# A change to a kernel

A Trainium2 kernel in Tile for eight cores. Each change is traced through the code before it is run; then its result is given, and at the end why.

## The reference

~~~python
import numpy as np
import jax
import jax.numpy as jnp
def _softmax(x, axis=-1):
    return jax.nn.softmax(x, axis=axis)
def _gelu(x):
    return jax.nn.gelu(x, approximate=True)
def _silu(x):
    return jax.nn.silu(x)
def _sigmoid(x):
    return jax.nn.sigmoid(x)
def _layernorm(x, axis=-1, eps=1e-05):
    m = jnp.mean(x, axis=axis, keepdims=True)
    v = jnp.var(x, axis=axis, keepdims=True)
    return (x - m) / jnp.sqrt(v + eps)
def _scatter_add(tgt, idx, src, axis=0):
    return tgt.at[idx].add(src)
def _segment_sum(src, seg, n):
    return jax.ops.segment_sum(src, seg, n)
kernel_name = 'mk_macaron_d1_jaxref_r4_2dcbd9'
def setup_float32(seed: int=0):
    np.random.seed(seed)
    _w = jnp.asarray
    def _L0_attn_setup():
        import jax, jax.numpy as jnp
        import numpy as np
        B, S, E, H, KVH = (2, 256, 512, 16, 4)
        D = E // H
        RATIO = H // KVH
        NEG = -1e+30
        EPS = 1e-08
        LAM_INIT = 0.8 - 0.6 * float(np.exp(-0.3 * 0))
        def _rope(t):
            d2 = t.shape[-1]
            theta = 1.0 / 10000.0 ** (jnp.arange(0, d2, 2, dtype=jnp.float32) / d2)
            ang = jnp.arange(t.shape[1], dtype=jnp.float32)[:, None] * theta[None, :]
            cos = jnp.cos(ang)[None, :, None, :]
            sin = jnp.sin(ang)[None, :, None, :]
            tr = t.reshape(*t.shape[:-1], d2 // 2, 2)
            re, im = (tr[..., 0], tr[..., 1])
            out = jnp.stack([re * cos - im * sin, re * sin + im * cos], axis=-1)
            return out.reshape(t.shape)
        key = jax.random.key(0)
        ks = jax.random.split(key, 10)
        sc = 0.02
        return {'x': jax.random.normal(ks[0], (B, S, E), jnp.float32), 'Wq': jax.random.normal(ks[1], (E, 2 * H * D), jnp.float32) * sc, 'Wk': jax.random.normal(ks[2], (E, 2 * KVH * D), jnp.float32) * sc, 'Wv': jax.random.normal(ks[3], (E, KVH * D), jnp.float32) * sc, 'Wo': jax.random.normal(ks[4], (E, E), jnp.float32) * sc, 'lq1': jax.random.normal(ks[5], (H, D), jnp.float32) * 0.1, 'lq2': jax.random.normal(ks[6], (H, D), jnp.float32) * 0.1, 'lk1': jax.random.normal(ks[7], (H, D), jnp.float32) * 0.1, 'lk2': jax.random.normal(ks[8], (H, D), jnp.float32) * 0.1, 'rms_w': jnp.ones((D,), jnp.float32)}
    _L0_attn_in = _L0_attn_setup()
    def _L0_ffn_setup():
        import jax, jax.numpy as jnp
        import numpy as np
        NUM_EXPERTS = 16
        C = 1.0
        key = jax.random.key(0)
        k1, k2, k3 = jax.random.split(key, 3)
        b, s, h = (4, 512, 512)
        return {'x': jax.random.normal(k1, (b, s, h), dtype=jnp.float32), 'router_w': jax.random.normal(k2, (h, NUM_EXPERTS), dtype=jnp.float32) * 0.02, 'router_b': jnp.zeros((NUM_EXPERTS,), dtype=jnp.float32), 'expert_w': jax.random.normal(k3, (h, h), dtype=jnp.float32) * 0.02, 'expert_b': jnp.zeros((h,), dtype=jnp.float32)}
    _L0_ffn_in = _L0_ffn_setup()
    _d = {'L0_attn_x': _L0_attn_in['x'], 'L0_attn_Wq': _L0_attn_in['Wq'], 'L0_attn_Wk': _L0_attn_in['Wk'], 'L0_attn_Wv': _L0_attn_in['Wv'], 'L0_attn_Wo': _L0_attn_in['Wo'], 'L0_attn_lq1': _L0_attn_in['lq1'], 'L0_attn_lq2': _L0_attn_in['lq2'], 'L0_attn_lk1': _L0_attn_in['lk1'], 'L0_attn_lk2': _L0_attn_in['lk2'], 'L0_attn_rms_w': _L0_attn_in['rms_w'], 'L0_ffn_router_w': _L0_ffn_in['router_w'], 'L0_ffn_router_b': _L0_ffn_in['router_b'], 'L0_ffn_expert_w': _L0_ffn_in['expert_w'], 'L0_ffn_expert_b': _L0_ffn_in['expert_b']}
    _x0 = _d['L0_attn_x']
    _d['L0_attn_x'] = jax.random.normal(jax.random.fold_in(jax.random.key(0), 1), (8, 512, 512), dtype=_x0.dtype)
    del _x0
    return _d
def reference_float32(L0_attn_x, L0_attn_Wq, L0_attn_Wk, L0_attn_Wv, L0_attn_Wo, L0_attn_lq1, L0_attn_lq2, L0_attn_lk1, L0_attn_lk2, L0_attn_rms_w, L0_ffn_router_w, L0_ffn_router_b, L0_ffn_expert_w, L0_ffn_expert_b):
    def _L0_attn_ref(x, Wq, Wk, Wv, Wo, lq1, lq2, lk1, lk2, rms_w):
        import jax, jax.numpy as jnp
        import numpy as np
        B, S, E, H, KVH = (2, 256, 512, 16, 4)
        D = E // H
        RATIO = H // KVH
        NEG = -1e+30
        EPS = 1e-08
        LAM_INIT = 0.8 - 0.6 * float(np.exp(-0.3 * 0))
        def _rope(t):
            d2 = t.shape[-1]
            theta = 1.0 / 10000.0 ** (jnp.arange(0, d2, 2, dtype=jnp.float32) / d2)
            ang = jnp.arange(t.shape[1], dtype=jnp.float32)[:, None] * theta[None, :]
            cos = jnp.cos(ang)[None, :, None, :]
            sin = jnp.sin(ang)[None, :, None, :]
            tr = t.reshape(*t.shape[:-1], d2 // 2, 2)
            re, im = (tr[..., 0], tr[..., 1])
            out = jnp.stack([re * cos - im * sin, re * sin + im * cos], axis=-1)
            return out.reshape(t.shape)
        b, s, _ = x.shape
        q = (x @ Wq).reshape(b, s, H, 2 * D)
        k = (x @ Wk).reshape(b, s, KVH, 2 * D)
        v = (x @ Wv).reshape(b, s, KVH, D)
        q = _rope(q)
        k = _rope(k)
        k = jnp.repeat(k, RATIO, axis=2)
        v = jnp.repeat(v, RATIO, axis=2)
        qd = q.reshape(b, s, H, 2, D)
        kd = k.reshape(b, s, H, 2, D)
        energy = jnp.einsum('bqhad,bkhad->bahqk', qd, kd)
        causal = jnp.triu(jnp.ones((s, s), dtype=bool), 1)
        energy = jnp.where(causal, NEG, energy)
        scores = jax.nn.softmax(energy / np.sqrt(D), axis=-1)
        lam = (jnp.exp(jnp.sum(lq1 * lk1, -1)) - jnp.exp(jnp.sum(lq2 * lk2, -1)) + LAM_INIT)[None, :, None, None]
        diff = scores[:, 0] - lam * scores[:, 1]
        diff = jnp.where(causal, NEG, diff)
        diff = jax.nn.softmax(diff, axis=-1)
        att = jnp.einsum('bhqv,bvhd->bqhd', diff, v)
        att = att * jax.lax.rsqrt(jnp.mean(att * att, axis=-1, keepdims=True) + EPS) * rms_w
        att = att * (1.0 - LAM_INIT)
        return att.reshape(b, s, E) @ Wo
    def _L0_ffn_ref(x, router_w, router_b, expert_w, expert_b):
        import jax, jax.numpy as jnp
        import numpy as np
        NUM_EXPERTS = 16
        C = 1.0
        b, s, h = x.shape
        bs = b * s
        k = min(int(bs * C / NUM_EXPERTS), bs)
        xf = x.reshape(bs, h)
        logits = xf @ router_w + router_b
        S = jax.nn.softmax(logits, axis=-1)
        G, idx = jax.lax.top_k(S.T, k)
        tokens = xf[idx]
        out = jnp.einsum('ekh,hd->ekd', tokens, expert_w) + expert_b
        weighted = G[..., None] * out
        y = jnp.zeros((bs, h), dtype=x.dtype).at[idx.reshape(-1)].add(weighted.reshape(-1, h))
        return y.reshape(b, s, h)
    x = L0_attn_x
    x = x + 0.5 * _L0_ffn_ref(_layernorm(x, axis=-1), L0_ffn_router_w, L0_ffn_router_b, L0_ffn_expert_w, L0_ffn_expert_b)
    x = x + _L0_attn_ref(_layernorm(x, axis=-1), L0_attn_Wq, L0_attn_Wk, L0_attn_Wv, L0_attn_Wo, L0_attn_lq1, L0_attn_lq2, L0_attn_lk1, L0_attn_lk2, L0_attn_rms_w)
    x = x + 0.5 * _L0_ffn_ref(_layernorm(x, axis=-1), L0_ffn_router_w, L0_ffn_router_b, L0_ffn_expert_w, L0_ffn_expert_b)
    return x
_drawn_inputs = setup_float32
def setup_float32(seed=0):
    import zlib
    import numpy as np
    out = dict(_drawn_inputs(seed))
    spreads = {'L0_attn_rms_w': (1.0, 0.2), 'L0_ffn_router_b': (0.0, 0.8), 'L0_ffn_expert_b': (0.0, 0.1)}
    factors = {'L0_attn_Wq': 8.0,
     'L0_attn_Wk': 8.0,
     'L0_attn_lq1': 8.0,
     'L0_attn_lq2': 8.0,
     'L0_attn_lk1': 8.0,
     'L0_attn_lk2': 8.0}
    for name, (base, spread) in spreads.items():
        noise = np.random.default_rng([zlib.crc32(name.encode()), seed]).standard_normal(out[name].shape)
        drawn = base * np.exp(spread * noise) if base else spread * noise
        out[name] = jnp.asarray(drawn.astype(out[name].dtype))
    for name, factor in factors.items():
        out[name] = (out[name] * factor).astype(out[name].dtype)
    return out
def setup_inputs():
    return {k: jnp.asarray(v).astype(jnp.bfloat16) for k, v in setup_float32(0).items()}
def reference(**inputs):
    out = reference_float32(**{k: v.astype(jnp.float32) for k, v in inputs.items()})
    return jax.tree.map(lambda v: v.astype(jnp.bfloat16), out)
~~~

## The kernel

This version passes the check below. Parts that the changes do not touch are left out, as marked.

~~~python
import contextlib
import numpy as np
import ml_dtypes
import concourse.tile as tile
import concourse.bass as bass
from concourse import mybir
F32 = mybir.dt.float32
F16 = mybir.dt.float16
BF16 = mybir.dt.bfloat16
I32 = mybir.dt.int32
ALU = mybir.AluOpType
ACTF = mybir.ActivationFunctionType
AX = mybir.AxisListType
B, S, E, H, KVH, D = 8, 512, 512, 16, 4, 32
NE = 16
LAM_INIT = 0.8 - 0.6 * float(np.exp(-0.3 * 0))
NEG = -1e30
RG = [list(range(8))]
def input_shard_spec():
    return {"L0_attn_x": (("core_a", "core_b", "hbm"), None, None)}
def _consts():
    p = np.arange(128)
    ident = np.eye(128, dtype=np.float32)
    sel32 = (p[:, None] % 32 == p[None, :] % 32).astype(np.float32)
    m32 = np.where(np.arange(32)[None, :] > (p[:, None] % 32), NEG, 0.0).astype(np.float32)
    ones = np.ones((128, 128), np.float32)
    mk = np.zeros((128, 4, 128), np.float32)
# ... lines 28 to 33 left out
    for scale in (1.0,):
# ... lines 35 to 61 left out
    m32f = m32
# ... lines 63 to 68 left out
def kernel(tc, ins, outs):
# ... lines 70 to 79 left out
    with contextlib.ExitStack() as es:
        P1 = es.enter_context(tc.sbuf_pool(name="persist", bufs=1))
        W = es.enter_context(tc.sbuf_pool(name="work", bufs=2))
        WE = es.enter_context(tc.sbuf_pool(name="workee", bufs=3))
        W4 = es.enter_context(tc.sbuf_pool(name="work4", bufs=4))
        PE_ = es.enter_context(tc.psum_pool(name="pse", bufs=4))
        PD = es.enter_context(tc.psum_pool(name="psd", bufs=2))
        PM = es.enter_context(tc.psum_pool(name="psm", bufs=1))
        cb = P1.tile([128, cb_np.shape[1]], BF16, name="cb")
        nc.sync.dma_start(out=cb[:], in_=cb_d[:])
        x_sb = P1.tile([128, 4, 512], BF16, name="x_sb")
        for t in range(4):
            (nc.scalar if t % 2 else nc.sync).dma_start(out=x_sb[:, t, :], in_=x_in[0][128 * t:128 * t + 128, :])
        rw = P1.tile([128, 4, 16], BF16, name="rw")
        nc.scalar.dma_start(out=rw[:], in_=ins["L0_ffn_router_w"].rearrange("(c p) n -> p c n", p=128))
        rb = P1.tile([1, 16], BF16, name="rb")
        nc.scalar.dma_start(out=rb[:], in_=ins["L0_ffn_router_b"].rearrange("(o n) -> o n", o=1))
        cf = P1.tile([128, cf_np.shape[1]], F32, name="cf")
        nc.sync.dma_start(out=cf[:], in_=cf_d[:])
        be = P1.tile([1, 512], BF16, name="be")
        nc.scalar.dma_start(out=be[:], in_=ins["L0_ffn_expert_b"].rearrange("(o n) -> o n", o=1))
        We = P1.tile([128, 4, 512], BF16, name="We")
        nc.sync.dma_start(out=We[:], in_=ins["L0_ffn_expert_w"].rearrange("(c p) n -> p c n", p=128))
        ci = P1.tile([128, 8], I32, name="ci")
        nc.scalar.dma_start(out=ci[:], in_=ci_d[:])
        c16 = P1.tile([128, 16], F16, name="c16")
        nc.scalar.dma_start(out=c16[:], in_=c16_d[:])
        lq = P1.tile([16, 4, 32], BF16, name="lq")
        for i, nm in enumerate(["lq1", "lk1", "lq2", "lk2"]):
            nc.scalar.dma_start(out=lq[:, i, :], in_=ins["L0_attn_" + nm][:, :])
        Wk = P1.tile([128, 4, 256], BF16, name="Wk")
        nc.sync.dma_start(out=Wk[:], in_=ins["L0_attn_Wk"].rearrange("(c p) n -> p c n", p=128))
        Wq = P1.tile([128, 4, 1024], BF16, name="Wq")
        nc.sync.dma_start(out=Wq[:], in_=ins["L0_attn_Wq"].rearrange("(c p) n -> p c n", p=128))
        Wv = P1.tile([128, 4, 128], BF16, name="Wv")
        nc.sync.dma_start(out=Wv[:], in_=ins["L0_attn_Wv"].rearrange("(c p) n -> p c n", p=128))
        rope = P1.tile([128, 4, 512], F32, name="rope")
        nc.sync.dma_start(out=rope[:], in_=rope_d[:].rearrange("p (a n) -> p a n", a=4))
        Wo = P1.tile([128, 4, 512], BF16, name="Wo")
        rmsw = P1.tile([128, 1], BF16, name="rmsw")
# ... lines 120 to 123 left out
        ident = cb[:, 0:128]
        ones = cb[:, 128:256]
        sel32 = cb[:, 256:384]
        m32 = cb[:, 384:416]
        mk = cb[:, 416:928].rearrange("p (j k) -> p j k", j=4)
# ... lines 129 to 135 left out
        m32f = cf[:, 662:694]
        mhalf = cf[:, 694:758]
        state = {}
        def weight_prep():
            csr_ps = PM.tile([128, 16], F32, name="csr_ps", tag="mm")
            for c in range(4):
                nc.tensor.matmul(csr_ps[:], ones, rw[:, c, :], start=(c == 0), stop=(c == 3))
            rb_ps = PM.tile([128, 16], F32, name="rb_ps", tag="mm")
            nc.tensor.matmul(rb_ps[:], ones[0:1, :], rb[:], start=True, stop=True)
            csr = P1.tile([128, 16], F32, name="csr")
            nc.vector.tensor_scalar(out=csr[:], in0=csr_ps[:], scalar1=-1.0, scalar2=None, op0=ALU.mult)
            rbb = P1.tile([128, 16], F32, name="rbb")
            nc.vector.tensor_copy(rbb[:], rb_ps[:])
            state["csr"], state["rbb"] = csr, rbb
        def weight_prep2():
            ce_ps = PM.tile([128, 512], F32, name="ce_ps", tag="mm")
            for c in range(4):
                nc.tensor.matmul(ce_ps[:], ones, We[:, c, :], start=(c == 0), stop=(c == 3))
            Wec = P1.tile([128, 4, 512], BF16, name="Wec")
            for c in range(4):
                nc.vector.scalar_tensor_tensor(out=Wec[:, c, :], in0=ce_ps[:], scalar=-1.0 / 512, in1=We[:, c, :], op0=ALU.mult, op1=ALU.add)
            be_ps = PM.tile([128, 512], F32, name="be_ps", tag="mm")
            nc.tensor.matmul(be_ps[:], ones[0:1, :], be[:], start=True, stop=True)
            beh = P1.tile([128, 512], F32, name="beh")
            nc.scalar.mul(beh[:], be_ps[:], 0.5)
            state["Wec"], state["beh"] = Wec, beh
        def attn_prep():
            Wqp = P1.tile([128, 4, 2, 2, 4, 128], BF16, name="Wqp", tag="big")
            Wkp = P1.tile([128, 4, 2, 2, 128], BF16, name="Wkp")
# ... lines 165 to 176 left out
            ropek = P1.tile([128, 4, 512], F32, name="ropek")
            for i in range(4):
                nc.gpsimd.tensor_scalar(out=ropek[:, i, :], in0=rope[:, i, :], scalar1=float(1.0 / np.sqrt(D)), scalar2=None, op0=ALU.mult)
            rmsws = P1.tile([128, 1], F32, name="rmsws")
            nc.gpsimd.tensor_scalar(out=rmsws[:], in0=rmsw[:], scalar1=float(1.0 - LAM_INIT), scalar2=None, op0=ALU.mult)
            lp = W.tile([16, 2, 32], F32, name="lp")
            nc.gpsimd.tensor_mul(lp[:, 0, :], lq[:, 0, :], lq[:, 1, :])
            nc.gpsimd.tensor_mul(lp[:, 1, :], lq[:, 2, :], lq[:, 3, :])
            ls = W.tile([16, 2], F32, name="ls")
            nc.vector.tensor_reduce(out=ls[:], in_=lp[:], axis=AX.X, op=ALU.add)
            le = W.tile([16, 2], F32, name="le")
            nc.scalar.activation(le[:], ls[:], ACTF.Exp)
            lamh = W.tile([16, 1], F32, name="lamh")
            nc.vector.scalar_tensor_tensor(out=lamh[:], in0=le[:, 0:1], scalar=LAM_INIT, in1=le[:, 1:2], op0=ALU.add, op1=ALU.subtract)
            lamr = W.tile([16, 4], F32, name="lamr")
            nc.vector.tensor_scalar(out=lamr[:], in0=lamoh[0:16, :], scalar1=lamh[:], scalar2=None, op0=ALU.mult)
            lam_ps = PM.tile([128, 4], F32, name="lam_ps", tag="mm")
            nc.tensor.matmul(lam_ps[:], lamsel[0:16, :], lamr[:], start=True, stop=True)
            lam = P1.tile([128, 4], F32, name="lam")
            nc.vector.tensor_copy(lam[:], lam_ps[:])
            lamc = P1.tile([128, 4, 2], F32, name="lamc")
# ... lines 198 to 200 left out
            vt = P1.tile([128, 4, 4, 33], BF16, name="vt")
            nc.gpsimd.memset(vt[:], 1.0)
            kz = P1.tile([128, 4, 2, 512], BF16, name="kz")
# ... lines 204 to 206 left out
        def stats(tag):
            st = P1.tile([128, 4, 6], F32, name="st" + tag)
            mv = P1.tile([128, 4, 2], F32, name="mv" + tag)
            ve = P1.tile([128, 4], F32, name="ve" + tag)
            rstd = P1.tile([128, 4], F32, name="rstd" + tag)
            def f(t, src):
                nc.vector.bn_stats(st[:, t, :], src)
                nc.vector.bn_aggr(mv[:, t, :], st[:, t, :])
                nc.gpsimd.tensor_scalar(out=ve[:, t:t + 1], in0=mv[:, t, 1:2], scalar1=1e-5, scalar2=None, op0=ALU.add)
                nc.gpsimd.tensor_tensor(out=rstd[:, t:t + 1], in0=ve[:, t:t + 1], in1=mhalf[:, 0:1], op=ALU.pow)
            return f, mv, rstd
        def transpose_tile(sb, dst, t, eng):
            tp = PM.tile([128, 4, 128], BF16, name="tp", tag="mm")
            for c in range(4):
                nc.tensor.transpose(tp[:, c, :], sb[:, c * 128:(c + 1) * 128], ident)
            if eng is nc.scalar:
                eng.copy(dst[:, :, t * 128:(t + 1) * 128], tp[:])
            else:
                eng.tensor_copy(dst[:, :, t * 128:(t + 1) * 128], tp[:])
        class FFN:
            def __init__(self, tag):
                self.tag = tag
                self.sf, self.mv, self.rstd = stats(tag)
                self.hiT = P1.tile([128, 4, 512], BF16, name="hiT" + tag, tag="hiT")
                self.loT = P1.tile([128, 4, 512], BF16, name="loT" + tag, tag="We") if tag == "f2" else None
                self.Sx = P1.tile([128, 4, 16], F32, name="Sx" + tag)
                self.ST = P1.tile([16, 512], F32, name="ST" + tag, tag="ST")
                self.y = P1.tile([128, 4, 512], F32, name="y" + tag, tag="y")
                self.rh = P1.tile([128, 4], F32, name="rh" + tag)
            def pre(self, *args):
                for _ in self.pre_steps(*args):
                    pass
            def pre_steps(self, t, src, hi, lo, eng):
                transpose_tile(hi, self.hiT, t, eng)
                yield
                if lo is not None:
                    transpose_tile(lo, self.loT, t, eng)
                yield
                self.sf(t, src)
                yield
                lg = PM.tile([128, 16], F32, name="lg", tag="mm")
                Ts = [self.hiT] + ([self.loT] if lo is not None else [])
                for i, T in enumerate(Ts):
                    for c in range(4):
                        nc.tensor.matmul(lg[:], T[:, c, t * 128:(t + 1) * 128], rw[:, c, :], start=(i == 0 and c == 0), stop=(i == len(Ts) - 1 and c == 3))
                yield
                l1 = W.tile([128, 16], F32, name="l1")
                nc.vector.scalar_tensor_tensor(out=l1[:], in0=state["csr"][:], scalar=self.mv[:, t, 0:1], in1=lg[:], op0=ALU.mult, op1=ALU.add)
                l2 = W.tile([128, 16], F32, name="l2")
                nc.vector.scalar_tensor_tensor(out=l2[:], in0=l1[:], scalar=self.rstd[:, t:t + 1], in1=state["rbb"][:], op0=ALU.mult, op1=ALU.add)
                yield
                mx = W.tile([128, 1], F32, name="lmx")
                nc.vector.tensor_reduce(out=mx[:], in_=l2[:], axis=AX.X, op=ALU.max, negate=True)
                ex = W.tile([128, 16], F32, name="lexp")
                sm = W.tile([128, 1], F32, name="lsm")
                nc.scalar.activation(ex[:], l2[:], ACTF.Exp, bias=mx[:], scale=1.0, accum_out=sm[:])
                yield
                rs = W.tile([128, 1], F32, name="lrs")
                nc.vector.reciprocal(rs[:], sm[:])
                nc.vector.tensor_scalar(out=self.Sx[:, t, :], in0=ex[:], scalar1=rs[:], scalar2=None, op0=ALU.mult)
                yield
                stp = PM.tile([16, 128], F32, name="stp", tag="mm")
                nc.tensor.transpose(stp[:], self.Sx[:, t, :], identf)
                yield
                nc.vector.tensor_copy(self.ST[:, t * 128:(t + 1) * 128], stp[:])
            def expert(self, t):
                nc.gpsimd.tensor_scalar(out=self.rh[:, t:t + 1], in0=self.rstd[:, t:t + 1], scalar1=0.5, scalar2=None, op0=ALU.mult)
                u = PM.tile([128, 512], F32, name="u", tag="mm")
                for c in range(4):
                    nc.tensor.matmul(u[:], self.hiT[:, c, t * 128:(t + 1) * 128], state["Wec"][:, c, :], start=(c == 0), stop=(c == 3))
                nc.scalar.activation(self.y[:, t, :], u[:], ACTF.Copy, scale=self.rh[:, t:t + 1])
                nc.gpsimd.tensor_tensor(out=self.y[:, t, :], in0=self.y[:, t, :], in1=state["beh"][:], op=ALU.add)
            def exchange(self):
                self.recv = P1.tile([16, 512], F32, name="recv" + self.tag, tag="recv")
                with tc.collective(replica_groups=RG, shared_outs=[self.recv[:]], sems=1) as cc:
                    (sem,) = cc.sems
                    inc = cc.remote_dma_broadcast_einops(self.recv[:], self.ST[:], remote_sem=sem, rearrange="R (S e) t -> S (R e) t")
                    cc.wait_inc(sem, inc, acquire=[self.recv[:]])
            def select(self):
                tag, recv = self.tag, self.recv
                vps = [PE_.tile([128, 512], F32, name="vps%d" % i, tag="en")[:] for i in range(2)]
                for r2 in range(2):
                    nc.tensor.matmul(vps[r2], selr[0:16, r2 * 128:(r2 + 1) * 128], recv[:], start=True, stop=True)
                vals_t = P1.tile([128, 1024], F32, name="vals" + tag, tag="vals")
# ... lines 291 to 293 left out
                NR = 7
                lo_i = P1.tile([128, NR + 1], I32, name="lo_i" + tag)
                thr_i = P1.tile([128, NR], I32, name="thr_i" + tag)
                bs_i = P1.tile([128, NR], I32, name="bs_i" + tag)
                nc.vector.memset(lo_i[:, 0:1], 0)
                for r in range(NR):
                    s = 26 - 4 * r
                    th = ci[:, 0:1] if r == 0 else thr_i[:, r:r + 1]
                    junk = P1.tile([128, 1024], BF16, name="junk")
                    cnt = W.tile([128, 1], F16, name="cnt")
# ... lines 304 to 307 left out
                    tot = PM.tile([128, 16], F32, name="tot", tag="mm")
# ... lines 309 to 311 left out
                    j2 = W.tile([128, 16], F32, name="j2")
                    idx = W.tile([128, 1], F32, name="idx")
# ... lines 314 to 321 left out
                tsel = W.tile([128, 2], F32, name="tsel")
                nc.vector.tensor_scalar(out=tsel[:], in0=ohe, scalar1=lo_i[:, NR:NR + 1].bitcast(F32), scalar2=None, op0=ALU.mult)
                tps = PM.tile([128, 2], F32, name="tps", tag="mm")
                nc.tensor.matmul(tps[:], pick, tsel[:], start=True, stop=True)
                tmine = P1.tile([128, 2], F32, name="tmine" + tag)
                nc.vector.tensor_copy(tmine[:], tps[:])
                tall = P1.tile([128, 8, 2], F32, name="tall" + tag)
# ... lines 329 to 332 left out
                ge = W.tile([128, 4, 16], F32, name="ge")
# ... lines 334 to 336 left out
                self.w = P1.tile([128, 4], F32, name="w" + tag)
# ... lines 338 to 348 left out
        x1 = P1.tile([128, 4, 512], F32, name="x1")
        sfa, mva, rstda = stats("at")
        xT = P1.tile([128, 4, 512], BF16, name="xT", tag="hiT")
        for t in range(4):
            nc.vector.scalar_tensor_tensor(out=x1[:, t, :], in0=f1.y[:, t, :], scalar=f1.w[:, t:t + 1], in1=x_sb[:, t, :], op0=ALU.mult, op1=ALU.add)
            sfa(t, x1[:, t, :])
            xn = W.tile([128, 512], BF16, name="xn")
            nc.vector.tensor_scalar(out=xn[:], in0=x1[:, t, :], scalar1=mva[:, t, 0:1], scalar2=rstda[:, t:t + 1], op0=ALU.subtract, op1=ALU.mult)
            transpose_tile(xn, xT, t, nc.scalar)
        qT = P1.tile([128, 2, 16, 4, 32], BF16, name="qT")
        kT = P1.tile([128, 2, 512], BF16, name="kT", tag="recv")
        kz = state["kz"]
        vt, Wqp, Wkp, lam = state["vt"], state["Wqp"], state["Wkp"], state["lam"]
        def proj(lhs, a, tab, dst):
            ps, sw = [PE_.tile([128, 512], F32, name="pj%d" % i, tag="en")[:] for i in range(2)]
            for c in range(4):
                nc.tensor.matmul(ps, lhs(c, 0), xT[:, c, :], start=(c == 0), stop=(c == 3))
            for c in range(4):
                nc.tensor.matmul(sw, lhs(c, 1), xT[:, c, :], start=(c == 0), stop=(c == 3))
            t1 = W.tile([128, 512], F32, name="t1")
            t2 = W.tile([128, 512], F32, name="t2")
            nc.vector.tensor_tensor(out=t1[:], in0=ps, in1=tab[:, 2 * a, :], op=ALU.mult)
            nc.vector.tensor_tensor(out=t2[:], in0=sw, in1=tab[:, 2 * a + 1, :], op=ALU.mult)
            nc.gpsimd.tensor_tensor(out=dst, in0=t1[:].rearrange("p (j q) -> p j q", q=32), in1=t2[:].rearrange("p (j q) -> p j q", q=32), op=ALU.add)
# ... lines 373 to 379 left out
        for t in range(4):
            ps = PM.tile([128, 128], F32, name="pv", tag="mm")
# ... lines 382 to 384 left out
        x2 = P1.tile([128, 4, 512], F32, name="x2", tag="Wq")
        att = P1.tile([128, 16, 4, 33], F32, name="att", tag="ropek")
        Zall = P1.tile([128, 16, 4, 2], F32, name="Zall")
        lamc = state["lamc"]
        f2 = FFN("f2")
        J = {}
        def s1(j, g):
            n = 32 * (j + 1)
            if g == 0:
                J[j] = dict(nmx=W4.tile([128, 4, 2], F32, name="nmx"), ee=WE.tile([128, 4, 2, 512], BF16, name="ee"))
            d = J[j]
            ee = d["ee"]
            if g == 0 and n % 128:
                nc.gpsimd.memset(ee[:, :, 0, n:128 * ((n + 127) // 128)], 0.0)
            en = []
            for a in range(2):
                e = PE_.tile([128, 512], F32, name="en", tag="en")
                nc.tensor.matmul(e[:, 0:n], qT[:, a, j, :, :].rearrange("p h q -> p (h q)"), kz[:, g, a, 0:n], start=True, stop=False)
                nc.tensor.matmul(e[:, n - 32:n], ident, m32, start=False, stop=True)
                en.append(e)
            for a, m in ((0, min(n, 64)), (1, n)):
                nc.vector.tensor_reduce(out=d["nmx"][:, g, a:a + 1], in_=en[a][:, 0:m], axis=AX.X, op=ALU.max, negate=True)
            for a in range(2):
                nc.scalar.activation(ee[:, g, a, 0:n], en[a][:, 0:n], ACTF.Exp, bias=d["nmx"][:, g, a:a + 1], scale=1.0, accum_out=Zall[:, j, g, a:a + 1])
        def small(j):
            d = J[j]
            ee = d["ee"]
            d["rz"] = rz = W4.tile([128, 4, 2], F32, name="rz")
            nc.vector.reciprocal(rz[:], Zall[:, j, :, :])
            nc.vector.tensor_tensor(out=rz[:], in0=lamc[:], in1=rz[:], op=ALU.mult)
            es = W.tile([128, 4, 2, 32], F32, name="es")
            nc.gpsimd.tensor_tensor(out=es[:], in0=ee[:, :, :, 0:32], in1=rz[:].unsqueeze(3).broadcast_to([128, 4, 2, 32]), op=ALU.mult)
            d["dg"] = dg = W4.tile([128, 4, 128], BF16, name="dg")
            for g in range(4):
                (nc.vector if g % 2 == 0 else nc.gpsimd).tensor_scalar(out=dg[:, g, :], in0=ident, scalar1=rz[:, g, 0:1], scalar2=None, op0=ALU.mult)
            d["ds"] = ds = W4.tile([128, 4, 32], F32, name="ds")
            nc.gpsimd.tensor_tensor(out=ds[:], in0=es[:, :, 0, :], in1=es[:, :, 1, :], op=ALU.add)
            if j == 0:
                nc.gpsimd.tensor_tensor(out=ds[:], in0=ds[:], in1=m32f.unsqueeze(1).broadcast_to([128, 4, 32]), op=ALU.add)
        def small2(j):
            d = J[j]
            rz = d["rz"]
            d["nM"] = nM = W4.tile([128, 4], F32, name="nM")
            nc.vector.tensor_reduce(out=nM[:], in_=d["ds"][:], axis=AX.X, op=ALU.max, negate=True)
            nc.vector.scalar_tensor_tensor(out=nM[:], in0=rz[:, :, 1], scalar=-1.0, in1=nM[:], op0=ALU.mult, op1=ALU.min)
        def prep_t(j, g):
            d = J[j]
            n = 32 * (j + 1)
            npad = 128 * ((n + 127) // 128)
            d["t%d" % g] = t_ = W4.tile([128, 512], BF16, name="t_")
            if npad > n:
                nc.gpsimd.memset(t_[:, n:npad], 0.0)
            nc.vector.tensor_scalar(out=t_[:, 0:n], in0=d["ee"][:, g, 1, 0:n], scalar1=d["rz"][:, g, 1:2], scalar2=d["nM"][:, g:g + 1], op0=ALU.mult, op1=ALU.add)
        def s2(j, g):
            d = J[j]
            nch = (j + 4) // 4
            ee, dg, t_ = d["ee"], d["dg"], d["t%d" % g]
            dT = PD.tile([128, 4, 128], F32, name="dT", tag="dT")
            d["PT%d" % g] = PT = W4.tile([128, 4, 128], BF16, name="PT")
            for ch in range(nch):
                last = ch == nch - 1
                nc.tensor.matmul(dT[:, ch, :], ee[:, g, 0, 128 * ch:128 * ch + 128], dg[:, g, :], start=True, stop=False)
                nc.tensor.matmul(dT[:, ch, :], t_[:, 128 * ch:128 * ch + 128], ident, start=False, stop=not last)
                if last:
                    nc.tensor.matmul(dT[:, ch, :], mk[:, j % 4, :], ident, start=False, stop=True)
            nc.scalar.activation(PT[:, 0:nch, :], dT[:, 0:nch, :], ACTF.Exp)
        def s2b(j, g):
            d = J[j]
            nch = (j + 4) // 4
            PT = d["PT%d" % g]
            if g == 0:
                d["att"] = PM.tile([128, 4, 33], F32, name="att_ps", tag="at", bufs=1)
            for ch in range(nch):
                nc.tensor.matmul(d["att"][:, g, :], PT[:, ch, :], vt[:, ch, g, :], start=(ch == 0), stop=(ch == nch - 1))
        def slow1(j, g):
            n = 32 * (j + 1)
            if g == 0:
                J[j] = dict(nmx=W4.tile([128, 4, 2], F32, name="nmx"), Z=W4.tile([128, 4, 2], F32, name="Z"), ee=[])
            d = J[j]
            if g == 0:
                d["eej"] = WE.tile([128, 4, 2, 512], BF16, name="ee")
            ee = d["eej"][:, g]
            tiles = [PE_.tile([128, 512], F32, name="en", tag="en")[:, 0:n] for a in range(2)]
            for a in range(2):
                nc.tensor.matmul(tiles[a], qT[:, a, j, :, :].rearrange("p h q -> p (h q)"), kz[:, g, a, 0:n], start=True, stop=False)
                nc.tensor.matmul(tiles[a][:, n - 32:n], ident, m32, start=False, stop=True)
            for a in range(2):
                nc.vector.tensor_reduce(out=d["nmx"][:, g, a:a + 1], in_=tiles[a], axis=AX.X, op=ALU.max, negate=True)
            for a in range(2):
                nc.scalar.activation(ee[:, a, 0:n], tiles[a], ACTF.Exp, bias=d["nmx"][:, g, a:a + 1], scale=1.0, accum_out=d["Z"][:, g, a:a + 1])
            nc.gpsimd.tensor_tensor(out=ee[:, 0, n - 32:n], in0=ee[:, 0, n - 32:n], in1=m32f, op=ALU.add)
            d["ee"].append(ee)
        def slow_small(j):
            d = J[j]
            Z = d["Z"]
            d["rz"] = rz = W4.tile([128, 4, 2], F32, name="rz")
            nc.vector.reciprocal(rz[:], Z[:])
            d["c"] = c_ = W4.tile([128, 4], F32, name="cc_")
            zl = W4.tile([128, 4], F32, name="zl")
            nc.gpsimd.tensor_tensor(out=zl[:], in0=Z[:, :, 0], in1=lam[:], op=ALU.mult)
            nc.gpsimd.tensor_tensor(out=c_[:], in0=zl[:], in1=rz[:, :, 1], op=ALU.mult)
            d["M"] = W4.tile([128, 4], F32, name="M")
            d["att"] = PM.tile([128, 4, 33], F32, name="att_ps", tag="at", bufs=1)
        def slow2(j, g):
# ... lines 489 to 493 left out
            if gi == 0:
                d["dT"] = PD.tile([128, 2, 4, 128], BF16, name="dT", tag="dT")
                d["PT"] = W.tile([128, 2, 4, 128], BF16, name="PTs", tag="xn")
            dT, PT, ee, M, rz = d["dT"], d["PT"], d["ee"][g], d["M"], d["rz"]
            dd = W.tile([128, 512], BF16, name="dd", tag="t1")
            e1c = W.tile([128, 512], BF16, name="e1c", tag="t2")
# ... lines 500 to 502 left out
            dn = W.tile([128, 512], BF16, name="dn", tag="t1")
# ... lines 504 to 508 left out
            if gi == 1:
                nc.scalar.activation(PT[:, :, 0:nch, :], dT[:, :, 0:nch, :], ACTF.Exp)
                for k in range(2):
                    gg = g - 1 + k
                    for ch in range(nch):
                        nc.tensor.matmul(d["att"][:, gg, :], PT[:, k, ch, :], vt[:, ch, gg, :], start=(ch == 0), stop=(ch == nch - 1))
        def s3(j):
            nc.vector.tensor_copy(att[:, j, :, :], J[j]["att"][:])
            del J[j]
            yield
            if j % 4 != 3:
                return
            t = j // 4
            av = att[:, 4 * t:4 * t + 4, :, :]
            sq = W.tile([128, 4, 4, 32], F32, name="sq", tag="t1")
            nc.gpsimd.tensor_tensor(out=sq[:], in0=av[:, :, :, 0:32], in1=av[:, :, :, 0:32], op=ALU.mult)
            yield
            ss = W.tile([128, 4, 4], F32, name="ss")
            nc.vector.tensor_reduce(out=ss[:], in_=sq[:], axis=AX.X, op=ALU.add)
            z2 = W.tile([128, 4, 4], F32, name="z2")
            nc.gpsimd.tensor_tensor(out=z2[:], in0=av[:, :, :, 32], in1=av[:, :, :, 32], op=ALU.mult)
            nc.vector.scalar_tensor_tensor(out=ss[:], in0=z2[:], scalar=1e-8 * 32, in1=ss[:], op0=ALU.mult, op1=ALU.add)
            nc.gpsimd.tensor_scalar(out=ss[:], in0=ss[:], scalar1=1.0 / 32, scalar2=None, op0=ALU.mult)
            nc.gpsimd.tensor_tensor(out=ss[:], in0=ss[:], in1=mhalf[:, 0:16].rearrange("p (a b) -> p a b", a=4), op=ALU.pow)
            yield
            an = W.tile([128, 4, 4, 32], BF16, name="an")
            nc.vector.tensor_tensor(out=an[:], in0=av[:, :, :, 0:32], in1=ss[:].unsqueeze(3).broadcast_to([128, 4, 4, 32]), op=ALU.mult)
            yield
            aT = PM.tile([128, 4, 4, 32], BF16, name="aT", tag="mm")
            for jj in range(4):
                nc.tensor.transpose(aT[:, jj, :, :].rearrange("p h q -> p (h q)"), an[:, jj, :, :].rearrange("p g d -> p (g d)"), ident)
            yield
            aTs = W.tile([128, 4, 4, 32], BF16, name="aTs")
            nc.vector.tensor_scalar(out=aTs[:].rearrange("p h j q -> p j h q"), in0=aT[:], scalar1=state["rmsws"][:], scalar2=None, op0=ALU.mult)
            yield
            op = PM.tile([128, 512], F32, name="op", tag="mm")
            for h in range(4):
                nc.tensor.matmul(op[:], aTs[:, h, :, :].rearrange("p j q -> p (j q)"), Wo[:, h, :], start=(h == 0), stop=(h == 3))
            yield
            nc.vector.tensor_tensor(out=x2[:, t, :], in0=op[:], in1=x1[:, t, :], op=ALU.add)
            hi = W.tile([128, 512], BF16, name="hi")
            nc.scalar.copy(hi[:], x2[:, t, :])
            lo = W.tile([128, 512], BF16, name="lo")
            nc.gpsimd.tensor_tensor(out=lo[:], in0=x2[:, t, :], in1=hi[:], op=ALU.subtract)
            yield
            yield from f2.pre_steps(t, x2[:, t, :], hi, lo, nc.vector)
            yield
            f2.expert(t)
        wait_small, wait_small2, wait_s2, wait_av, tails = [], [], [], [], []
        def slot(k=1):
            if wait_s2:
                jg = wait_s2.pop(0)
                s2(*jg)
            else:
                jg = None
            if wait_av:
                j, g = wait_av.pop(0)
                s2b(j, g)
                if g == 3:
                    tails.append(s3(j))
                    next(tails[-1])
            if jg:
                wait_av.append(jg)
            if wait_small2:
                j = wait_small2.pop(0)
                small2(j)
                wait_s2.extend((j, g) for g in range(4))
            if wait_small and wait_small[0][1] <= 0:
                j = wait_small.pop(0)[0]
                small(j)
                wait_small2.append(j)
            for w in wait_small:
                w[1] -= 1
            if wait_s2:
                prep_t(*wait_s2[0])
            for _ in range(k):
                if tails and next(tails[0], "end") == "end":
                    tails.pop(0)
        ET = mybir.EngineType
        with tc.manual_schedule(engines={ET.PE, ET.Activation, ET.DVE, ET.Pool}):
            for j in range(16):
                for g in range(4):
                    s1(j, g)
                    slot()
                    if g == 3:
                        wait_small.append([j, 1])
            while wait_small or wait_small2 or wait_s2 or wait_av or tails:
                slot(2)
        ok1 = W.tile([128, 128], F32, name="ok1")
        zf = Zall[:].rearrange("p a b c -> p (a b c)")
        nc.vector.tensor_scalar(out=ok1[:], in0=zf, scalar1=1e-30, scalar2=None, op0=ALU.is_ge)
        okc = W.tile([128, 2], F32, name="okc")
# ... lines 601 to 604 left out
        ok2 = W.tile([128, 2, 16, 4], F32, name="ok2")
# ... lines 606 to 609 left out
        okp = PM.tile([1, 2], F32, name="okp", tag="mm")
        nc.tensor.matmul(okp[:], onecol, okc[:], start=True, stop=True)
        oks = W.tile([1, 1], F32, name="oks")
        nc.vector.tensor_reduce(out=oks[:], in_=okp[:], axis=AX.X, op=ALU.add)
        bad = W.tile([1, 1], I32, name="bad")
# ... lines 615 to 630 left out
        x3 = P1.tile([128, 4, 512], BF16, name="x3", tag="x_sb")
        for t in range(4):
            nc.vector.scalar_tensor_tensor(out=x3[:, t, :], in0=f2.y[:, t, :], scalar=f2.w[:, t:t + 1], in1=x2[:, t, :], op0=ALU.mult, op1=ALU.add)
        every = P1.tile([128, 8, 2048], BF16, name="every", tag="big")
# ... lines 635 to 642 left out
~~~

## The check

Each version is built for the chip and then run in the instruction-level simulator with its race detector on. The run must end, and the outputs must be finite and agree with the reference within bounds. A version can fail by a data race, a semaphore race, a deadlock, NaN or inf, wrong values, a read of memory that it has not written, or a refusal by the build. The simulator fills memory that was never written with NaN and refuses most reads of bytes that still belong to an earlier tile. Tile gives a tile its slot at its first write; tiles of one tag take their slots in the order in which the code first writes them, while other ready work may be reordered; a deadlock over slots is found when the kernel is built. The race detector takes semaphore waits and drains, with what follows from them, as order. Queue order serves between TensorE's matmuls and transposes, except in the row-tile case below; on another engine it does not order a compute instruction's write after an earlier compute instruction's read, whatever the distance. It also counts as data races, when nothing orders them, two engines on one PSUM bank and 32-partition quadrant, reads included; two matmuls from different row tiles of one tiling mode into one bank and quadrant; and two Pool instructions in which different Q7 cores both read or both write the same 16 partitions, the cores being counted from each operand's start partition. A wait on an engine's compute instruction covers its earlier compute instructions. Most reads of SBUF or PSUM bytes last written under another tensor's name are refused, padding included.

## Change 1, to the kernel above

~~~diff
--- before.py
+++ after.py
@@ -80,7 +80,6 @@
     with contextlib.ExitStack() as es:
         P1 = es.enter_context(tc.sbuf_pool(name="persist", bufs=1))
         W = es.enter_context(tc.sbuf_pool(name="work", bufs=2))
-        WE = es.enter_context(tc.sbuf_pool(name="workee", bufs=3))
         W4 = es.enter_context(tc.sbuf_pool(name="work4", bufs=4))
         PE_ = es.enter_context(tc.psum_pool(name="pse", bufs=4))
         PD = es.enter_context(tc.psum_pool(name="psd", bufs=2))
@@ -388,81 +387,97 @@
         lamc = state["lamc"]
         f2 = FFN("f2")
         J = {}
-        def s1(j, g):
+        eeb = P1.tile([128, 16384], BF16, name="eeb", tag="big")
+        def ee_view(j):
+            if j >= 8:
+                o = ((15 - j) % 4) * 4096
+                return eeb[:, o:o + 4096].rearrange("p (g a n) -> p g a n", g=4, a=2)
+            return eeb[:, (7 - j) * 2048:(8 - j) * 2048].rearrange("p (g a n) -> p g a n", g=4, a=2)
+        def units(j):
+            k = 4 if j < 4 else 2 if j < 8 else 1
+            return [list(range(g, g + k)) for g in range(0, 4, k)]
+        def s1(j, gs):
             n = 32 * (j + 1)
-            if g == 0:
-                J[j] = dict(nmx=W4.tile([128, 4, 2], F32, name="nmx"), ee=WE.tile([128, 4, 2, 512], BF16, name="ee"))
+            k = len(gs)
+            g0 = gs[0]
+            if g0 == 0:
+                J[j] = dict(nmx=W4.tile([128, 4, 2], F32, name="nmxf", bufs=8), ee=ee_view(j))
             d = J[j]
             ee = d["ee"]
-            if g == 0 and n % 128:
+            if g0 == 0 and n % 128:
                 nc.gpsimd.memset(ee[:, :, 0, n:128 * ((n + 127) // 128)], 0.0)
             en = []
             for a in range(2):
-                e = PE_.tile([128, 512], F32, name="en", tag="en")
-                nc.tensor.matmul(e[:, 0:n], qT[:, a, j, :, :].rearrange("p h q -> p (h q)"), kz[:, g, a, 0:n], start=True, stop=False)
-                nc.tensor.matmul(e[:, n - 32:n], ident, m32, start=False, stop=True)
+                e = PE_.tile([128, k, 512 // k], F32, name="en", tag="en")
+                for i, g in enumerate(gs):
+                    nc.tensor.matmul(e[:, i, 0:n], qT[:, a, j, :, :].rearrange("p h q -> p (h q)"), kz[:, g, a, 0:n], start=True, stop=False)
+                    nc.tensor.matmul(e[:, i, n - 32:n], ident, m32, start=False, stop=True)
                 en.append(e)
             for a, m in ((0, min(n, 64)), (1, n)):
-                nc.vector.tensor_reduce(out=d["nmx"][:, g, a:a + 1], in_=en[a][:, 0:m], axis=AX.X, op=ALU.max, negate=True)
+                nc.vector.tensor_reduce(out=d["nmx"][:, g0:g0 + k, a], in_=en[a][:, :, 0:m], axis=AX.X, op=ALU.max, negate=True)
             for a in range(2):
-                nc.scalar.activation(ee[:, g, a, 0:n], en[a][:, 0:n], ACTF.Exp, bias=d["nmx"][:, g, a:a + 1], scale=1.0, accum_out=Zall[:, j, g, a:a + 1])
+                for i, g in enumerate(gs):
+                    nc.scalar.activation(ee[:, g, a, 0:n], en[a][:, i, 0:n], ACTF.Exp, bias=d["nmx"][:, g, a:a + 1], scale=1.0, accum_out=Zall[:, j, g, a:a + 1])
         def small(j):
             d = J[j]
             ee = d["ee"]
-            d["rz"] = rz = W4.tile([128, 4, 2], F32, name="rz")
+            d["rz"] = rz = W4.tile([128, 4, 2], F32, name="rzf", bufs=8)
             nc.vector.reciprocal(rz[:], Zall[:, j, :, :])
             nc.vector.tensor_tensor(out=rz[:], in0=lamc[:], in1=rz[:], op=ALU.mult)
-            es = W.tile([128, 4, 2, 32], F32, name="es")
-            nc.gpsimd.tensor_tensor(out=es[:], in0=ee[:, :, :, 0:32], in1=rz[:].unsqueeze(3).broadcast_to([128, 4, 2, 32]), op=ALU.mult)
             d["dg"] = dg = W4.tile([128, 4, 128], BF16, name="dg")
             for g in range(4):
-                (nc.vector if g % 2 == 0 else nc.gpsimd).tensor_scalar(out=dg[:, g, :], in0=ident, scalar1=rz[:, g, 0:1], scalar2=None, op0=ALU.mult)
-            d["ds"] = ds = W4.tile([128, 4, 32], F32, name="ds")
-            nc.gpsimd.tensor_tensor(out=ds[:], in0=es[:, :, 0, :], in1=es[:, :, 1, :], op=ALU.add)
+                nc.gpsimd.tensor_scalar(out=dg[:, g, :], in0=ident, scalar1=rz[:, g, 0:1], scalar2=None, op0=ALU.mult)
+            es = W.tile([128, 4, 2, 32], F32, name="es")
+            nc.vector.tensor_tensor(out=es[:], in0=ee[:, :, :, 0:32], in1=rz[:].unsqueeze(3).broadcast_to([128, 4, 2, 32]), op=ALU.mult)
+            ds = W.tile([128, 4, 32], F32, name="ds")
+            nc.vector.tensor_tensor(out=ds[:], in0=es[:, :, 0, :], in1=es[:, :, 1, :], op=ALU.add)
             if j == 0:
-                nc.gpsimd.tensor_tensor(out=ds[:], in0=ds[:], in1=m32f.unsqueeze(1).broadcast_to([128, 4, 32]), op=ALU.add)
-        def small2(j):
-            d = J[j]
-            rz = d["rz"]
-            d["nM"] = nM = W4.tile([128, 4], F32, name="nM")
-            nc.vector.tensor_reduce(out=nM[:], in_=d["ds"][:], axis=AX.X, op=ALU.max, negate=True)
+                nc.vector.tensor_tensor(out=ds[:], in0=ds[:], in1=m32f.unsqueeze(1).broadcast_to([128, 4, 32]), op=ALU.add)
+            d["nM"] = nM = W4.tile([128, 4], F32, name="nMf", bufs=8)
+            nc.vector.tensor_reduce(out=nM[:], in_=ds[:], axis=AX.X, op=ALU.max, negate=True)
             nc.vector.scalar_tensor_tensor(out=nM[:], in0=rz[:, :, 1], scalar=-1.0, in1=nM[:], op0=ALU.mult, op1=ALU.min)
-        def prep_t(j, g):
+        def prep_t(j, gs):
             d = J[j]
             n = 32 * (j + 1)
             npad = 128 * ((n + 127) // 128)
-            d["t%d" % g] = t_ = W4.tile([128, 512], BF16, name="t_")
+            k = len(gs)
+            d["t%d" % gs[0]] = t_ = W4.tile([128, k, 512 // k], BF16, name="t_")
             if npad > n:
-                nc.gpsimd.memset(t_[:, n:npad], 0.0)
-            nc.vector.tensor_scalar(out=t_[:, 0:n], in0=d["ee"][:, g, 1, 0:n], scalar1=d["rz"][:, g, 1:2], scalar2=d["nM"][:, g:g + 1], op0=ALU.mult, op1=ALU.add)
-        def s2(j, g):
+                nc.gpsimd.memset(t_[:, :, n:npad], 0.0)
+            for i, g in enumerate(gs):
+                nc.vector.tensor_scalar(out=t_[:, i, 0:n], in0=d["ee"][:, g, 1, 0:n], scalar1=d["rz"][:, g, 1:2], scalar2=d["nM"][:, g:g + 1], op0=ALU.mult, op1=ALU.add)
+        def s2(j, gs):
             d = J[j]
             nch = (j + 4) // 4
-            ee, dg, t_ = d["ee"], d["dg"], d["t%d" % g]
-            dT = PD.tile([128, 4, 128], F32, name="dT", tag="dT")
-            d["PT%d" % g] = PT = W4.tile([128, 4, 128], BF16, name="PT")
-            for ch in range(nch):
-                last = ch == nch - 1
-                nc.tensor.matmul(dT[:, ch, :], ee[:, g, 0, 128 * ch:128 * ch + 128], dg[:, g, :], start=True, stop=False)
-                nc.tensor.matmul(dT[:, ch, :], t_[:, 128 * ch:128 * ch + 128], ident, start=False, stop=not last)
-                if last:
-                    nc.tensor.matmul(dT[:, ch, :], mk[:, j % 4, :], ident, start=False, stop=True)
-            nc.scalar.activation(PT[:, 0:nch, :], dT[:, 0:nch, :], ACTF.Exp)
-        def s2b(j, g):
+            k = len(gs)
+            ee, dg, t_ = d["ee"], d["dg"], d["t%d" % gs[0]]
+            dT = PD.tile([128, k, 4 // k, 128], F32, name="dT", tag="dT")
+            d["PT%d" % gs[0]] = PT = W4.tile([128, k, 4 // k, 128], BF16, name="PT")
+            for i, g in enumerate(gs):
+                for ch in range(nch):
+                    last = ch == nch - 1
+                    cs = slice(128 * ch, 128 * ch + 128)
+                    nc.tensor.matmul(dT[:, i, ch, :], ee[:, g, 0, cs], dg[:, g, :], start=True, stop=False)
+                    nc.tensor.matmul(dT[:, i, ch, :], t_[:, i, cs], ident, start=False, stop=not last)
+                    if last:
+                        nc.tensor.matmul(dT[:, i, ch, :], mk[:, j % 4, :], ident, start=False, stop=True)
+            nc.scalar.activation(PT[:, :, 0:nch, :], dT[:, :, 0:nch, :], ACTF.Exp)
+        def s2b(j, gs):
             d = J[j]
             nch = (j + 4) // 4
-            PT = d["PT%d" % g]
-            if g == 0:
+            PT = d["PT%d" % gs[0]]
+            if gs[0] == 0:
                 d["att"] = PM.tile([128, 4, 33], F32, name="att_ps", tag="at", bufs=1)
-            for ch in range(nch):
-                nc.tensor.matmul(d["att"][:, g, :], PT[:, ch, :], vt[:, ch, g, :], start=(ch == 0), stop=(ch == nch - 1))
+            for i, g in enumerate(gs):
+                for ch in range(nch):
+                    nc.tensor.matmul(d["att"][:, g, :], PT[:, i, ch, :], vt[:, ch, g, :], start=(ch == 0), stop=(ch == nch - 1))
         def slow1(j, g):
             n = 32 * (j + 1)
             if g == 0:
                 J[j] = dict(nmx=W4.tile([128, 4, 2], F32, name="nmx"), Z=W4.tile([128, 4, 2], F32, name="Z"), ee=[])
             d = J[j]
             if g == 0:
-                d["eej"] = WE.tile([128, 4, 2, 512], BF16, name="ee")
+                d["eej"] = ee_view(j)
             ee = d["eej"][:, g]
             tiles = [PE_.tile([128, 512], F32, name="en", tag="en")[:, 0:n] for a in range(2)]
             for a in range(2):
@@ -512,27 +527,34 @@
                     gg = g - 1 + k
                     for ch in range(nch):
                         nc.tensor.matmul(d["att"][:, gg, :], PT[:, k, ch, :], vt[:, ch, gg, :], start=(ch == 0), stop=(ch == nch - 1))
+        T = {}
         def s3(j):
-            nc.vector.tensor_copy(att[:, j, :, :], J[j]["att"][:])
+            t = j // 4
+            av = att[:, j, :, :]
+            nc.vector.tensor_copy(av, J[j]["att"][:])
             del J[j]
-            yield
-            if j % 4 != 3:
+            if t not in T:
+                T[t] = [W.tile([128, 4, 4, 32], BF16, name="an"), 0]
+            T[t][1] += 1
+            done = T[t][1] == 4
+            an = T[t][0]
+            yield
+            sq = W4.tile([128, 4, 32], F32, name="sq")
+            nc.gpsimd.tensor_tensor(out=sq[:], in0=av[:, :, 0:32], in1=av[:, :, 0:32], op=ALU.mult)
+            z2 = W4.tile([128, 4], F32, name="z2")
+            nc.gpsimd.tensor_tensor(out=z2[:], in0=av[:, :, 32], in1=av[:, :, 32], op=ALU.mult)
+            yield
+            ss = W4.tile([128, 4], F32, name="ss")
+            nc.vector.tensor_reduce(out=ss[:], in_=sq[:], axis=AX.X, op=ALU.add)
+            nc.vector.tensor_scalar(out=z2[:], in0=z2[:], scalar1=1e-8, scalar2=None, op0=ALU.mult)
+            nc.vector.scalar_tensor_tensor(out=ss[:], in0=ss[:], scalar=1.0 / 32, in1=z2[:], op0=ALU.mult, op1=ALU.add)
+            yield
+            nc.gpsimd.tensor_tensor(out=ss[:], in0=ss[:], in1=mhalf[:, 0:4], op=ALU.pow)
+            yield
+            nc.vector.tensor_tensor(out=an[:, j % 4], in0=av[:, :, 0:32], in1=ss[:].unsqueeze(2).broadcast_to([128, 4, 32]), op=ALU.mult)
+            if not done:
                 return
-            t = j // 4
-            av = att[:, 4 * t:4 * t + 4, :, :]
-            sq = W.tile([128, 4, 4, 32], F32, name="sq", tag="t1")
-            nc.gpsimd.tensor_tensor(out=sq[:], in0=av[:, :, :, 0:32], in1=av[:, :, :, 0:32], op=ALU.mult)
-            yield
-            ss = W.tile([128, 4, 4], F32, name="ss")
-            nc.vector.tensor_reduce(out=ss[:], in_=sq[:], axis=AX.X, op=ALU.add)
-            z2 = W.tile([128, 4, 4], F32, name="z2")
-            nc.gpsimd.tensor_tensor(out=z2[:], in0=av[:, :, :, 32], in1=av[:, :, :, 32], op=ALU.mult)
-            nc.vector.scalar_tensor_tensor(out=ss[:], in0=z2[:], scalar=1e-8 * 32, in1=ss[:], op0=ALU.mult, op1=ALU.add)
-            nc.gpsimd.tensor_scalar(out=ss[:], in0=ss[:], scalar1=1.0 / 32, scalar2=None, op0=ALU.mult)
-            nc.gpsimd.tensor_tensor(out=ss[:], in0=ss[:], in1=mhalf[:, 0:16].rearrange("p (a b) -> p a b", a=4), op=ALU.pow)
-            yield
-            an = W.tile([128, 4, 4, 32], BF16, name="an")
-            nc.vector.tensor_tensor(out=an[:], in0=av[:, :, :, 0:32], in1=ss[:].unsqueeze(3).broadcast_to([128, 4, 4, 32]), op=ALU.mult)
+            del T[t]
             yield
             aT = PM.tile([128, 4, 4, 32], BF16, name="aT", tag="mm")
             for jj in range(4):
@@ -554,7 +576,7 @@
             yield from f2.pre_steps(t, x2[:, t, :], hi, lo, nc.vector)
             yield
             f2.expert(t)
-        wait_small, wait_small2, wait_s2, wait_av, tails = [], [], [], [], []
+        wait_small, wait_s2, wait_av, tails = [], [], [], []
         def slot(k=1):
             if wait_s2:
                 jg = wait_s2.pop(0)
@@ -562,21 +584,17 @@
             else:
                 jg = None
             if wait_av:
-                j, g = wait_av.pop(0)
-                s2b(j, g)
-                if g == 3:
+                j, gs = wait_av.pop(0)
+                s2b(j, gs)
+                if gs[-1] == 3:
                     tails.append(s3(j))
                     next(tails[-1])
             if jg:
                 wait_av.append(jg)
-            if wait_small2:
-                j = wait_small2.pop(0)
-                small2(j)
-                wait_s2.extend((j, g) for g in range(4))
             if wait_small and wait_small[0][1] <= 0:
                 j = wait_small.pop(0)[0]
                 small(j)
-                wait_small2.append(j)
+                wait_s2.extend((j, u) for u in units(j))
             for w in wait_small:
                 w[1] -= 1
             if wait_s2:
@@ -586,14 +604,14 @@
                     tails.pop(0)
         ET = mybir.EngineType
         with tc.manual_schedule(engines={ET.PE, ET.Activation, ET.DVE, ET.Pool}):
-            for j in range(16):
-                for g in range(4):
-                    s1(j, g)
+            for j in reversed(range(16)):
+                for u in units(j):
+                    s1(j, u)
                     slot()
-                    if g == 3:
-                        wait_small.append([j, 1])
-            while wait_small or wait_small2 or wait_s2 or wait_av or tails:
-                slot(2)
+                    if u[-1] == 3:
+                        wait_small.append([j, 0])
+            while wait_small or wait_s2 or wait_av or tails:
+                slot(3)
         ok1 = W.tile([128, 128], F32, name="ok1")
         zf = Zall[:].rearrange("p a b c -> p (a b c)")
         nc.vector.tensor_scalar(out=ok1[:], in0=zf, scalar1=1e-30, scalar2=None, op0=ALU.is_ge)
~~~

### Trace

1. The hunks, in order.
 - Pool `WE` is removed.
 - `eeb` is added: [128, 16384] BF16 in `P1`, tag "big", cut by `ee_view(j)`. `units(j)` groups heads.
 - `s1`, `prep_t`, `s2` and `s2b` take a list `gs`; `en`, `t_`, `dT`, `PT` become [128, k, ...].
 - `small` absorbs `small2`; `es` and `ds` work moves to DVE, `dg` to Pool; `rzf`, `nMf`, `nmxf` get bufs=8; `ds` moves to `W`.
 - `slow1` uses `ee_view(j)`.
 - `s3` normalises per j, with `T` counting four j's.
 - `slot` loses `wait_small2`; the main loop runs j from 15 to 0; the drain is `slot(3)`.

2. Space and the tag "big". `eeb` takes 16384 × 2 = 32768 bytes per partition. `every` is 8 × 2048 × 2 = 32768 and already sizes that slot. `WE` gave back 3 × 8192 bytes; the new small tiles cost a few KiB at most (`sq` in `W4`: 4 × 512). The total falls. First writes run `Wqp`, `eeb`, `every`. The last printed use of `Wqp` is taking it for the projections, before `s1(15, [0])`; `every` comes after the slow path. No cycle there.

3. Views. j=15,14,13,12 give offsets 0, 4096, 8192, 12288; j=11..8 repeat them; each is (4, 2, 512). For j<8 the ranges are 2048 wide as (4, 2, 256): j=7 at 0, j=0 at 14336..16384. The largest n there is 256 at j=7, and the pad for j=4..6 ends at 256. All in bounds.

4. Does a later j overwrite `eeb` before an earlier j's reads are issued? There is no tile rotation here; Tile orders what the code traces, so the trace order must be right. Slots are numbered by trip: j=15 is 0–3, j=11 is 16–19, j=8 is 28–31, j=7 is 32–33, j=4 is 38–39, then j=3,2,1,0 are 40–43.
 After slot 3, `[15, 0]` is queued. Slot 4 does `small(15)` and `prep_t(15,[0])`; slots 5–8 do s2 for g=0..3. So j=15 is finished at slot 8, and j=11 first writes its range at slot 16.
 j=11: small in 20, s2 in 21–24; j=7 and j=6 overwrite it from 32. j=10 ends at 28; j=5 starts at 36. j=9: small at 28, s2 in 29–32; j=3 writes at 40. j=8: small at 32, s2 in 33–36; j=1 writes at 42.
 Every overwrite follows the last traced read, so it is an ordinary WAR that Tile orders.

5. Does the backlog over-subscribe `dg` (4 buffers)? With `manual_schedule`, a fifth live one would wait on a later instruction. Queue `wait_s2` after each slot:
 - 34: [8:2, 8:3, 7a, 7b], after `small(7)`.
 - 36: [7a, 7b, 6a, 6b]. 38: [6a, 6b, 5a, 5b].
 - 40: [5a, 5b, 4a, 4b]. 41: [5b, 4a, 4b, 3].
 - 42: [4a, 4b, 3, 2]. 43: [4b, 3, 2, 1].
 - 44: 4b is popped first, then `small(0)`: [3, 2, 1, 0].
 Live `dg` at 43: j=4,3,2,1, exactly four. At 44 the s2 of 4b is traced before `small(0)`, so j=4's buffer is free: again four. `rzf` and `nMf` have eight. `nmxf` dies inside its own s1 calls. It fits with nothing to spare.

6. `prep_t(*wait_s2[0])` runs once at the end of each slot, and the next slot pops that same head. Can a head be prepped twice or never? The head is popped every slot that starts with a non-empty queue, and `small` only appends behind. Once each. `t_` and `PT` live about one slot, with four buffers.

7. PSUM groups. For k=4, `e` is [128, 4, 128] F32: 2048 bytes, one bank. For i=0: matmul start=True on 0:n, then the mask with start=False on n-32:n; then i=1 starts. The Trainium skill says a start clears the written-bits of the whole bank, but not the data. Group i=0 is already complete, so its sums stay. `dT` is the same: start, accumulate, and mask on the last chunk, before the next (i, ch). `att` closes each g before the next. Banks pass from PE to DVE to ACT by data dependence: the exp needs `nmx` of that same `en[a]`.

8. Shapes. The reduce is [128, k, m] to `nmx[:, g0:g0+k, a]`, [128, k]. For k=2, `dT` is [128, 2, 2, 128] with nch=2 for j=4..7; for k=4 nch=1; for k=1 nch is 3 or 4. `t_` at k=2 is 256 wide, npad 256. All agree.

9. Unwritten reads. s2 reads `ee[:, g, 0, ...]` to 128·nch: 0:n from the exp, n:npad from the Pool memset over all g at g0==0. a=1 is read only 0:n. `t_` is memset on n:npad. For j=3, 7, 11, 15 n is a multiple of 128. All bytes are written for this j under the name `eeb`.

10. `small` on DVE: `es` reads `ee` and `rz`, both SBUF at partition 0; `ds` and `m32f` likewise, so no quadrant mismatch arises. Pool touches only `ident`, `rz`, `dg`, all SBUF, all full-partition, so each Q7 core stays on its own partitions. The chain es→ds→nM is the old formula.

11. `s3`. Old: (sum + z²·1e-8·32)/32. New: sum/32 + z²·1e-8. Equal. `an[:, j % 4]` gets four writes; the `done` j of a group is its fourth, e.g. j=12 for t=3. Tails advance head-first, so the other three writes are traced before j=12's transposes. `an` has two buffers; t=2's first write comes only after t=3's last tail has ended, so the growing tail backlog holds no slot. `next(tails[-1])` only does the copy out of PSUM, so `att_ps` (one buffer) is read before the next j's first s2b, and tag "mm" (one buffer) is never interleaved between tails.

12. Reversed order: t=3 reaches `x2` and `f2` first. Each `f2` column block is indexed by t, and no step reads another t. The drain ends only when `tails` is empty, so all four t are done.

13. Slow path: most of `slow2` and the caller of `s3` are left out. What is printed keeps working: `ee_view(j)[:, g]` has 0:n in range, and `T` is empty after the main loop, so the count restarts per t.

14. Weighing. No fault was found. The riskiest access is `eeb` reuse without rotation; the offset line `((15 - j) % 4) * 4096` with small one slot after s1 closes it by several slots. Next is `dg` at exactly four live, closed by popping `wait_s2` before `small`. What remains is the unseen slow path. The forecast is that the version passes.

Verdict before the run: it passes the check (chance of passing: 86 in 100).

### Result

The version passed the check.

## Why change 1 passed

A near version produced NaN or inf:

~~~text
concourse.bass_interp.WorkerFailure: Worker process crashed during simulation: 1 (exit code 1), 2 (exit code 1), 3 (exit code 1), 4 (exit code 1), 5 (exit code 1), 6 (exit code 1), 7 (exit code 1), 8 (exit code 1)
Worker 1 raised bass_rust.NonfiniteError: dt.float32@dT_1956_set:[[512, 128], [1, 384]]_acted has 201 nonfinite elements, 0.408935546875%
(The other workers' errors are in this exception's `raised`, and on stderr.)
~~~

From that version to this one:

~~~diff
--- before.py
+++ after.py
@@ -393,5 +393,5 @@
                 o = ((15 - j) % 4) * 4096
                 return eeb[:, o:o + 4096].rearrange("p (g a n) -> p g a n", g=4, a=2)
-            return eeb[:, j * 2048:(j + 1) * 2048].rearrange("p (g a n) -> p g a n", g=4, a=2)
+            return eeb[:, (7 - j) * 2048:(8 - j) * 2048].rearrange("p (g a n) -> p g a n", g=4, a=2)
         def units(j):
             k = 4 if j < 4 else 2 if j < 8 else 1
~~~

The most fragile place is reuse of `eeb` without tile rotation. Tile keeps the traced order of accesses that conflict, so an overwrite must be traced after the last read.

The line is `eeb[:, (7 - j) * 2048:(8 - j) * 2048]`. With j falling, j=7 and 6 take j=11's 4096 columns, 5 and 4 take j=10's, 3 and 2 take j=9's, 1 and 0 take j=8's. Counting trips from 0, s2 of j=11 ends at 24 and j=7 writes from 32; s2 of j=8 ends at 36 and j=1 writes at 42.

The near version used `j * 2048`, so j=7 got 14336..16384, inside j=8's 12288..16384. Trip 32 writes j=7's heads 0 and 1 over j=8's head 2 before `small(8)`, and trip 33 overwrites head 3; s2 of those heads runs at 35 and 36. j=8's `rz` then meets j=7's `ee` (head 2's `nM` is itself formed from j=7's values, head 3's from j=8's), so an Exp likely overflows. The message fits: 201 bad elements at 0.408935546875% means 49152 = 128 × 384, three chunks, which only j=8 to 11 have. That j=8 is the one is likely; the message does not name it. No race is needed: every access is ordered, in the wrong order. The same overwriting order on a chip is not run.

The trace in hindsight. The forecast was right. Step 4 decided it: its trip numbers recount correctly (24 against 32, 28 against 36, 32 against 40, 36 against 42), and step 3's ranges for j=7 and j=0 are right.

Step 14 credits "`((15 - j) % 4) * 4096`" as the closing line, which covers only j of 8 and above; the line the near version shows to be critical is the `(7 - j)` one, already counted in steps 3 and 4.

Step 5's exact fit of four live `dg` recounts, and the pass settles that it builds. Step 13 rests on left-out lines of `slow2` and its caller; step 2 leans on unprinted use of `Wqp`.

To carry over. When rotating tiles are replaced by hand-cut views of one buffer, list each view's range against the traced trip of its last read, especially where the view size changes and the loop runs downwards. Tile will faithfully order an overwrite that is traced too early.
